# A change to a kernel

A Trainium2 kernel in Tile. Each change is traced through the code before it is run; then its result is given, and at the end why.

## The inputs

The reference program's inputs, by name, type and shape:

~~~text
x: float32 [8, 256, 1024]
ctx_4096: float32 [8, 256, 1024]
L0_attn_q_weight: float32 [1024, 1024]
L0_attn_q_scale: float32 [1024]
L0_attn_k_weight: float32 [256, 1024]
L0_attn_k_scale: float32 [256]
L0_attn_v_weight: float32 [256, 1024]
L0_attn_v_scale: float32 [256]
L0_attn_o_weight: float32 [1024, 1024]
L0_attn_o_scale: float32 [1024]
L0_xattn_Wq_d: float32 [1024, 128]
L0_xattn_W_qk: float32 [128, 1024]
L0_xattn_Wkv_d: float32 [1024, 64]
L0_xattn_Wv_u: float32 [64, 1024]
L0_ffn_U1: float32 [1024, 256]
L0_ffn_V1: float32 [256, 5504]
L0_ffn_U2: float32 [2752, 256]
L0_ffn_V2: float32 [256, 1024]
L0_ffn_b1: float32 [5504]
L0_ffn_b2: float32 [1024]
~~~

## The kernel

This version passes the check below.

~~~python
from contextlib import ExitStack
import numpy as np
import concourse.bass as bass
import concourse.tile as tile
from concourse import mybir
from concourse.masks import make_identity
from concourse._compat import with_exitstack
F32 = mybir.dt.float32
F32R = mybir.dt.float32r
U8 = mybir.dt.uint8
AF = mybir.ActivationFunctionType
ALU = mybir.AluOpType
AX = mybir.AxisListType
PSUM = bass.MemoryType.PSUM
P = 128
FMAX = float(np.finfo(np.float32).max)
@with_exitstack
def decoder_layer(
    ctx: ExitStack,
    tc: tile.TileContext,
    x: bass.AP,
    cx: bass.AP,
    qw: bass.AP,
    qs: bass.AP,
    kw: bass.AP,
    ks: bass.AP,
    vw: bass.AP,
    vs: bass.AP,
    ow: bass.AP,
    os_: bass.AP,
    wqd: bass.AP,
    wqk: bass.AP,
    wkvd: bass.AP,
    wvu: bass.AP,
    u1: bass.AP,
    v1: bass.AP,
    u2: bass.AP,
    v2: bass.AP,
    b1: bass.AP,
    b2: bass.AP,
    out: bass.AP,
):
    nc = tc.nc
    B, S, E = x.shape
    NT = B * S // P
    TB = S // P
    EC = E // P
    H, KVH, HD = 32, 8, 32
    KVD = KVH * HD
    XH, XD = 16, 64
    R = u1.shape[1]
    RC = R // P
    INTER = u2.shape[0]
    NF = (INTER + P - 1) // P
    FULL = INTER // P
    LAST = INTER - FULL * P
    xf = x.rearrange("b (t p) e -> (b t) p e", p=P)
    cf = cx.rearrange("b (t p) e -> (b t) p e", p=P)
    of = out.rearrange("b (t p) e -> (b t) p e", p=P)
    const = ctx.enter_context(tc.tile_pool(name="const", bufs=1, side="left"))
    stat = ctx.enter_context(tc.tile_pool(name="stat", bufs=1, side="left"))
    small = ctx.enter_context(tc.tile_pool(name="small", bufs=4, side="left"))
    dram = ctx.enter_context(tc.tile_pool(name="dram", bufs=1, space=bass.MemoryType.DRAM))
    wt = ctx.enter_context(tc.tile_pool(name="weights", bufs=1, side="right"))
    psA = ctx.enter_context(tc.tile_pool(name="psA", bufs=2, space=PSUM))
    psB = ctx.enter_context(tc.tile_pool(name="psB", bufs=1, space=PSUM))
    pss = ctx.enter_context(tc.tile_pool(name="pss", bufs=4, space=PSUM))
    pso = ctx.enter_context(tc.tile_pool(name="pso", bufs=1, space=PSUM))
    xin = ctx.enter_context(tc.tile_pool(name="x_in", bufs=4, side="left"))
    wk_ = ctx.enter_context(tc.tile_pool(name="work", bufs=1, side="left"))
    ident = const.tile([P, P], F32, name="ident")
    make_identity(nc, ident)
    ones = const.tile([P, P], F32, name="ones")
    nc.gpsimd.memset(ones, 1.0)
    mhalf = const.tile([P, TB], F32, name="mhalf")
    nc.gpsimd.memset(mhalf, -0.5)
    sel = const.tile([8, TB, P], F32, name="sel")
    nc.gpsimd.memset(sel, 1.0)
    for t in range(TB):
        nc.gpsimd.affine_select(
            sel[:, t, :], sel[:, t, :], [[1, P]], ALU.is_ge, 0.0,
            base=4 * t * 32, channel_multiplier=-32,
        )
        nc.gpsimd.affine_select(
            sel[:, t, :], sel[:, t, :], [[-1, P]], ALU.is_ge, 0.0,
            base=31 - 4 * t * 32, channel_multiplier=32,
        )
    x1 = dram.tile([NT, P, E], F32, name="x1")
    x2 = dram.tile([NT, P, E], F32, name="x2")
    dve, act = nc.vector.tensor_copy, nc.scalar.copy
    turn = [0]
    def bank(shape, name):
        turn[0] += 1
        if turn[0] % 3 == 1:
            return psB.tile(shape, F32, tag="psB", name=name)
        return psA.tile(shape, F32, tag="psA", name=name)
    def moments(mv, j, xs):
        st = small.tile([P, 2, 6], F32, tag="st", name="st")
        for h in range(2):
            nc.vector.bn_stats(st[:, h, :], xs[:, h * 512 : (h + 1) * 512])
        nc.vector.bn_aggr(mv[:, j, :], st.rearrange("p a b -> p (a b)"))
    def inv_std(rs, mv):
        nc.gpsimd.tensor_scalar_add(rs, mv[:, :, 1], 1e-5)
        nc.gpsimd.tensor_tensor(rs, rs, mhalf[:, : rs.shape[1]], ALU.pow)
    idle, credit = [], [0.0]
    def need(st):
        while not st.ready:
            idle.pop(0)()
    def statistics(st, mv, rs, tiles, first=False):
        st.ready = False
        def piece(j, h):
            if h == 0:
                st.six = small.tile([P, 2, 6], F32, tag="st", name="st")
            nc.vector.bn_stats(st.six[:, h, :], tiles[j][:, h * 512 : (h + 1) * 512])
            if h == 1:
                nc.vector.bn_aggr(mv[:, j, :], st.six.rearrange("p a b -> p (a b)"))
                if j == TB - 1:
                    inv_std(rs, mv)
                    st.ready = True
        pieces = [lambda j=j, h=h: piece(j, h) for j in range(TB) for h in range(2)]
        idle[:] = pieces + idle if first else idle + pieces
    mv2 = [stat.tile([P, TB, 2], F32, name=f"mv2_{b}") for b in range(B)]
    rs2 = [stat.tile([P, TB], F32, name=f"rs2_{b}") for b in range(B)]
    mv3 = [stat.tile([P, TB, 2], F32, name=f"mv3_{b}") for b in range(B)]
    rs3 = [stat.tile([P, TB], F32, name=f"rs3_{b}") for b in range(B)]
    def normed_half(x_, mv, rs, h):
        xn = wk_.tile([P, 512], F32, tag="xn", name="xn", bufs=2)
        nc.vector.tensor_scalar(
            xn, x_[:, h * 512 : (h + 1) * 512], mv, rs, ALU.subtract, ALU.mult
        )
        return xn
    def four_T(src, name):
        ps = bank([P, 4, P], name)
        for k in range(4):
            nc.tensor.transpose(ps[:, k, :], src[:, k * P : (k + 1) * P], ident)
        return ps
    class State:
        pass
    later, ripe = [], []
    def settle():
        now = list(ripe)
        ripe[:] = later
        later.clear()
        for f in now:
            f()
    class Part:
        def __init__(self, us, main, ahead=None):
            self.us, self.main, self.todo = us, main, ahead
        def ahead(self):
            if self.todo is not None:
                self.todo()
                self.todo = None
    queue = []
    def run_part():
        settle()
        p = queue.pop(0)
        p.ahead()
        if queue:
            queue[0].ahead()
        p.main()
        credit[0] += p.us
        while idle and credit[0] > 1.7:
            credit[0] -= 1.7
            idle.pop(0)()
        if not idle:
            credit[0] = 0.0
    qT_w = [wt.tile([P, EC, P], F32R, tag=f"qw{c}", name=f"qT_w{c}") for c in range(EC)]
    kT_w = wt.tile([P, EC, KVD], F32R, tag="kw", name="kT_w")
    vT_w = wt.tile([P, EC, KVD], F32R, tag="vw", name="vT_w")
    oT_w = wt.tile([P, EC, E], F32R, tag="ow", name="oT_w")
    v_sc = wt.tile([P, KVD], F32, tag="v_sc", name="v_sc")
    o_sc = wt.tile([P, E], F32, tag="o_sc", name="o_sc")
    def load_x(b):
        out = []
        for t in range(TB):
            xs = xin.tile([P, E], F32, tag="xin", name="xs")
            nc.sync.dma_start(xs, xf[b * TB + t])
            out.append(xs)
        return out
    xb, xr = {}, {}
    prow = wk_.tile([20, P], F32, tag="z", name="prow", bufs=2)
    for gh in range(2):
        nc.sync.dma_start(
            prow[gh * 4 : (gh + 1) * 4, :].rearrange("r (j d) -> r j d", d=HD),
            qs[gh * 512 : (gh + 1) * 512].rearrange("(j r d) -> r j d", j=4, r=4),
        )
    nc.sync.dma_start(prow[8:10, :], ks.rearrange("(c p) -> c p", p=P))
    nc.sync.dma_start(prow[10:12, :], vs.rearrange("(c p) -> c p", p=P))
    nc.sync.dma_start(prow[12:20, :], os_.rearrange("(c p) -> c p", p=P))
    pcol = wt.tile([P, 20], F32, name="pcol")
    ps = bank([P, 20], "ps_p")
    nc.tensor.transpose(ps, prow, ident[:20, :20])
    nc.vector.tensor_copy(pcol, ps)
    scol = wt.tile([P, 20], F32, name="scol")
    blocks = []
    def block(put, t, col, w, q=False, o=False):
        a = State()
        a.put, a.t, a.col, a.rows, a.q, a.o = put, t, col, w, q, o
        blocks.append(a)
    def columns(dst, t):
        return lambda e0: dst[:, e0 : e0 + 4, t * P : (t + 1) * P]
    for t in range(2):
        block(columns(kT_w, t), t, 8 + t, kw)
    for c in range(2):
        block(columns(qT_w[c], 0), c, c, qw, q=True)
    for t in range(2):
        block(columns(vT_w, t), t, 10 + t, vw)
    for c in range(2, EC):
        block(columns(qT_w[c], 0), c, c, qw, q=True)
    for t in range(EC):
        block(columns(oT_w, t), t, 12 + t, ow, o=True)
    room = ["oh1a", "oh1b", "ol1a", "ol1b", "oh0b", "ol0b", "oh0a", "ol0a"]
    where = room + room[:6] + room[:4] + room[:2]
    after = {}
    for i in range(len(room), len(where)):
        last = max(k for k in range(i) if where[k] == where[i])
        after.setdefault(last, []).append(i)
    def weight_load(i):
        a = blocks[i]
        a.w = wk_.tile([P, E], F32, tag=where[i], name="w")
        if a.q:
            gh, r = a.t // 4, a.t % 4
            for j in range(4):
                r0 = ((gh * 4 + j) * 4 + r) * HD
                nc.sync.dma_start(a.w[j * HD : (j + 1) * HD, :], a.rows[r0 : r0 + HD, :])
        elif a.o:
            rows = a.rows[a.t * P : (a.t + 1) * P, :]
            for c in range(EC):
                nc.sync.dma_start(
                    a.w[:, c * P : (c + 1) * P].rearrange("p (j d) -> p j d", d=HD),
                    rows.rearrange("p (g j r d) -> p g r j d", g=2, j=4, r=4)[:, c // 4, c % 4],
                )
        else:
            nc.sync.dma_start(a.w, a.rows[a.t * P : (a.t + 1) * P, :])
    def weight_sum(i):
        a = blocks[i]
        total = small.tile([P, 1], F32, tag="rs", name="total")
        nc.vector.tensor_reduce(total, a.w, AX.X, ALU.add, apply_absolute_value=True)
        s = small.tile([P, 1], F32, tag="s", name="s")
        nc.vector.tensor_scalar(s, total, 1.0 / E, 1e-8, ALU.mult, ALU.max)
        nc.gpsimd.tensor_scalar_mul(total, total, 0.0)
        nc.gpsimd.tensor_add(s, s, total)
        nc.gpsimd.tensor_mul(scol[:, a.col : a.col + 1], s, pcol[:, a.col : a.col + 1])
    def weight_turn(i):
        a = blocks[i]
        for h in range(2):
            nc.scalar.activation(
                a.put(4 * h), four_T(a.w[:, h * 512 : (h + 1) * 512], "ps_w"), AF.Sign
            )
    def weight_next(i):
        weight_turn(i)
        weight_sum(i)
        for k in after.get(i, []):
            weight_load(k)
    def scale_part(col0, n, dst):
        box = {}
        def ahead():
            box["dg"] = wk_.tile([P, n, P], F32, tag="xn", name="dg", bufs=2)
            for k in range(n):
                nc.gpsimd.tensor_scalar_mul(
                    box["dg"][:, k, :], ident, scol[:, col0 + k : col0 + k + 1]
                )
        def main():
            ps = bank([P, n, P], "ps_d")
            for k in range(n):
                nc.tensor.matmul(ps[:, k, :], ones, box["dg"][:, k, :], start=True, stop=True)
            nc.vector.tensor_copy(dst, ps.rearrange("p k c -> p (k c)"))
        return Part(0.3 * n, main, ahead)
    def weight(i):
        return Part(1.1, lambda: weight_next(i))
    def split(hi, lo, src):
        nc.scalar.copy(hi, src)
        nc.vector.tensor_sub(lo, src, hi)
    def nan_to_num(dst, y, shape, then):
        fin = wk_.tile(shape, U8, tag="fin", name="fin", bufs=2)
        tmp = wk_.tile(shape, F32, tag="z", name="tmp", bufs=2)
        nc.vector.tensor_scalar(dst, y, 0.0, 1e6, ALU.max, ALU.min)
        nc.gpsimd.tensor_scalar(tmp, y, 0.0, -1e6, ALU.min, ALU.max)
        nc.gpsimd.tensor_add(dst, dst, tmp)
        nc.vector.tensor_scalar(fin, y, 0.0, 0.0, ALU.mult, ALU.is_equal)
        def finish():
            nc.vector.copy_predicated(dst, fin, y)
            if then is not None:
                then()
        later.append(finish)
    def ln_parts(st, b):
        def ahead(q):
            t, h = q // 2, q % 2
            need(st)
            st.xn = getattr(st, "xn", {})
            st.xn[q] = normed_half(xb[b][t], st.mv[:, t, 0:1], st.rs[:, t : t + 1], h)
        def main(q):
            t, h = q // 2, q % 2
            if q == 0:
                st.xh = wk_.tile([P, EC, S], F32R, tag="xh", name="xh")
                st.xl = wk_.tile([P, EC, S], F32R, tag="xl", name="xl")
            ps = four_T(st.xn.pop(q), "ps_t")
            e4, t4 = slice(h * 4, (h + 1) * 4), slice(t * P, (t + 1) * P)
            split(st.xh[:, e4, t4], st.xl[:, e4, t4], ps)
        return [Part(0.5, lambda q=q: main(q), lambda q=q: ahead(q)) for q in range(2 * TB)]
    def ln_moments(st, b):
        st.mv = small.tile([P, TB, 2], F32, tag="mv1", name="mv1")
        st.rs = small.tile([P, TB], F32, tag="rs1", name="rs1")
        statistics(st, st.mv, st.rs, xb[b], first=True)
    def proj_T(st, w, col0, dst, then=None):
        box = {}
        def main(i):
            if i == 0:
                box["ps"] = bank([P, 2, S], "ps_q")
                box["y"] = wk_.tile([P, 2, S], F32, tag="y", name="y", bufs=2)
            ps, y = box["ps"], box["y"]
            for e in range(EC):
                for x_ in (st.xh, st.xl):
                    nc.tensor.matmul(
                        ps[:, i, :],
                        w(i, e),
                        x_[:, e, :],
                        start=(e == 0 and x_ is st.xh),
                        stop=(e == EC - 1 and x_ is st.xl),
                    )
            if i == 1:
                for k in range(2):
                    nc.scalar.activation(
                        y[:, k, :], ps[:, k, :], AF.Copy,
                        scale=scol[:, col0 + k : col0 + k + 1],
                    )
                nan_to_num(dst(), y, [P, 2, S], then)
        return [Part(2.0, lambda i=i: main(i)) for i in range(2)]
    def first_chunk(st, w, col, dst, scale=None):
        ps = bank([P, S], "ps_q1")
        for e in range(EC):
            for x_ in (st.xh, st.xl):
                nc.tensor.matmul(
                    ps, w(e), x_[:, e, :],
                    start=(e == 0 and x_ is st.xh),
                    stop=(e == EC - 1 and x_ is st.xl),
                )
        y = wk_.tile([P, S], F32, tag="y", name="y1", bufs=2)
        nc.scalar.activation(y, ps, AF.Copy, scale=scol[:, col : col + 1])
        fin = wk_.tile([P, S], U8, tag="fin", name="fin", bufs=2)
        tmp = wk_.tile([P, S], F32, tag="z", name="tmp", bufs=2)
        nc.vector.tensor_scalar(dst, y, 0.0, 1e6, ALU.max, ALU.min)
        nc.vector.tensor_scalar(tmp, y, 0.0, -1e6, ALU.min, ALU.max)
        nc.vector.tensor_scalar(fin, y, 0.0, 0.0, ALU.mult, ALU.is_equal)
        nc.vector.tensor_add(dst, dst, tmp)
        nc.vector.copy_predicated(dst, fin, y)
        if scale is not None:
            nc.vector.tensor_scalar_mul(dst, dst, scale)
    def q_parts(st, c0):
        return proj_T(
            st, lambda i, e: qT_w[c0 + i][:, e, :], c0, lambda: st.qT[:, c0 : c0 + 2, :]
        )
    K_SCALE = float(1.0 / np.sqrt(np.float32(HD)))
    def k_parts(st):
        def dst():
            st.kT = wk_.tile([P, 2, S], F32, tag="kT", name="kT", bufs=2)
            st.qT = wk_.tile([P, EC, S], F32, tag="qT", name="qT", bufs=2)
            return st.kT
        def then():
            nc.vector.tensor_scalar_mul(st.kT, st.kT, K_SCALE)
        return proj_T(st, lambda i, e: kT_w[:, e, i * P : (i + 1) * P], 8, dst, then)
    def v_parts(st):
        box = {}
        def main(t):
            if t == 0:
                box["ps"] = bank([P, TB, KVD], "ps_v")
                box["y"] = wk_.tile([P, TB, KVD], F32, tag="y", name="y", bufs=2)
            ps, y = box["ps"], box["y"]
            for e in range(EC):
                for x_ in (st.xh, st.xl):
                    nc.tensor.matmul(
                        ps[:, t, :],
                        x_[:, e, t * P : (t + 1) * P],
                        vT_w[:, e, :],
                        start=(e == 0 and x_ is st.xh),
                        stop=(e == EC - 1 and x_ is st.xl),
                    )
            if t == TB - 1:
                for k in range(TB):
                    nc.vector.tensor_mul(y[:, k, :], ps[:, k, :], v_sc)
                st.v = wk_.tile([P, TB, KVD], F32, tag="v", name="v", bufs=2)
                nan_to_num(st.v, y, [P, TB, KVD], None)
        return [Part(2.0, lambda t=t: main(t)) for t in range(TB)]
    def o_parts(st, t, h):
        b = st.b
        g = b * TB + t
        box = {}
        def main(half):
            if half == 0:
                box["ps"] = bank([P, 512], "ps_o")
            ps = box["ps"]
            for c in range(half * EC // 2, (half + 1) * EC // 2):
                for o_ in (st.oh, st.ol):
                    nc.tensor.matmul(
                        ps,
                        o_[c // 4][:, c % 4, t * P : (t + 1) * P],
                        oT_w[:, c, h * 512 : (h + 1) * 512],
                        start=(c == 0 and o_ is st.oh),
                        stop=(c == EC - 1 and o_ is st.ol),
                    )
            if half:
                y = wk_.tile([P, 512], F32, tag="y", name="y", bufs=2)
                nc.vector.tensor_mul(y, ps, o_sc[:, h * 512 : (h + 1) * 512])
                z = wk_.tile([P, 512], F32, tag="z", name="z", bufs=2)
                def then():
                    xs = xr[b][t][:, h * 512 : (h + 1) * 512]
                    nc.gpsimd.tensor_add(xs, xs, z)
                    if h == 1:
                        later.append(leave)
                def leave():
                    nc.gpsimd.dma_start(x1[g], xr[b][t])
                    if t == TB - 1:
                        statistics(xts[b], mv2[b], rs2[b], xr[b])
                nan_to_num(z, y, [P, 512], then)
        return [Part(2.0, lambda i=i: main(i)) for i in range(2)]
    def turned(p):
        ps = bank([P, TB, S], "ps_pt")
        for k in range(TB):
            for t in range(TB):
                nc.tensor.transpose(
                    ps[:, k, t * P : (t + 1) * P], p[:, t, k * P : (k + 1) * P], ident
                )
        pT = wk_.tile([P, TB, S], F32, tag="pT", name="pT", bufs=4)
        nc.scalar.copy(pT, ps)
        return pT
    class Self:
        def __init__(self, st, c):
            self.st, self.c = st, c
        def scores(self):
            st, c = self.st, self.c
            s = [pss.tile([P, TB, S], F32, tag="pss", name="s") for _ in range(4)]
            for t in range(TB):
                for j in range(4):
                    p0 = 32 * j
                    nc.tensor.matmul(
                        s[j][:, t, :],
                        st.qT[p0 : p0 + 32, c, t * P : (t + 1) * P],
                        st.kT[p0 : p0 + 32, c // 4, :],
                        start=True,
                        stop=True,
                    )
            return s
        def sums(self):
            self.po = pso.tile([P, 2, S], F32, tag="pso", name="po")
            nc.tensor.transpose(self.po[:8, 1, :P], self.sm.rearrange("p t j -> p (t j)"), ident)
            self.rT = wk_.tile([8, P], F32, tag="rT", name="rT")
            nc.vector.tensor_copy(self.rT, self.po[:8, 1, :P])
        def weighted(self, pTs):
            for k in range(TB):
                for j in range(4):
                    g, p0 = 4 * (self.c // 4) + j, 32 * j
                    nc.tensor.matmul(
                        self.po[p0 : p0 + 32, 0, :],
                        self.st.v[:, k, g * HD : (g + 1) * HD],
                        pTs[j][:, k, :],
                        start=(k == 0),
                        stop=(k == TB - 1),
                    )
        def early(self):
            for t in range(TB):
                nc.tensor.matmul(
                    self.po[:, 1, t * P : (t + 1) * P], sel[:, t, :], self.rT,
                    start=True, stop=True,
                )
            self.rb = wk_.tile([P, S], F32, tag="rb", name="rb")
            nc.scalar.copy(self.rb, self.po[:, 1, :])
        def late(self):
            st, c = self.st, self.c
            if c == 0:
                i = st.b % 2
                st.oh, st.ol = [
                    [wk_.tile([P, 4, S], F32R, tag=f"{n}{i}{h}", name=n) for h in "ab"]
                    for n in ("oh", "ol")
                ]
            nc.vector.tensor_mul(self.rb, self.po[:, 0, :], self.rb)
            split(st.oh[c // 4][:, c % 4, :], st.ol[c // 4][:, c % 4, :], self.rb)
    class Cross:
        def __init__(self, st, c):
            self.st, self.c = st, c
        def scores(self):
            st, c = self.st, self.c
            s = [pss.tile([P, TB, S], F32, tag="pss", name="s") for _ in range(4)]
            for i in range(2):
                for t in range(TB):
                    for j in range(2):
                        p0 = XD * j
                        nc.tensor.matmul(
                            s[2 * i + j][:, t, :],
                            st.cqk[p0 : p0 + XD, 2 * c + i, t * P : (t + 1) * P],
                            st.ckv[p0 : p0 + XD, :],
                            start=True,
                            stop=True,
                        )
            return s
        def sums(self):
            pass
        def weighted(self, pTs):
            self.po = pso.tile([P, 2, S], F32, tag="pso", name="po")
            for i in range(2):
                for k in range(TB):
                    for j in range(2):
                        nc.tensor.matmul(
                            self.po[XD * j : XD * (j + 1), i, :],
                            self.st.ckvT[:, k, :],
                            pTs[2 * i + j][:, k, :],
                            start=(k == 0),
                            stop=(k == TB - 1),
                        )
        def early(self):
            self.ol = wk_.tile([P, 2, S], F32, tag=("oh0a", "oh0b")[self.c % 2], name="ol")
            nc.vector.tensor_copy(self.ol, self.po)
        def late(self):
            ps = bank([P, TB, 4 * XD], "ps_o")
            for t in range(TB):
                for i in range(2):
                    nc.tensor.matmul(
                        ps[:, t, i * P : (i + 1) * P],
                        self.ol[:, i, t * P : (t + 1) * P],
                        xw.wvu[:, 2 * self.c + i, :],
                        start=True,
                        stop=True,
                    )
            y = wk_.tile([P, TB, 4 * XD], F32, tag="y", name="y", bufs=2)
            nc.vector.tensor_mul(
                y.rearrange("p t (h d) -> p (t h) d", h=4),
                ps.rearrange("p t (h d) -> p (t h) d", h=4),
                self.sm.rearrange("p t h -> p (t h)").unsqueeze(2).to_broadcast([P, 4 * TB, XD]),
            )
            for t in range(TB):
                xs = self.st.x[t][:, self.c * 4 * XD : (self.c + 1) * 4 * XD]
                nc.gpsimd.tensor_add(xs, xs, y[:, t, :])
    def step(cur, prev, parts, extra=None):
        s = cur.scores()
        nm = small.tile([P, 4, TB], F32, tag="nm", name="nm")
        cur.sm = small.tile([P, TB, 4], F32, tag="sm", name="sm")
        due = prev.prev if prev is not None else None
        if due is not None:
            due.early()
        pTs = []
        for j in range(4):
            nc.vector.tensor_reduce(nm[:, j, :], s[j], AX.X, ALU.max, negate=True)
            if prev is not None:
                pTs.append(turned(prev.p[j]))
        for p in queue[: min(parts, 2)]:
            p.ahead()
        if due is not None:
            due.late()
        cur.p, cur.prev = [], prev
        exps = []
        def exp(j, t):
            if t == 0:
                cur.p.append(wk_.tile([P, TB, S], F32, tag="p", name="p", bufs=4))
            nc.scalar.activation(
                cur.p[j][:, t, :], s[j][:, t, :], AF.Exp,
                bias=nm[:, j, t : t + 1], accum_out=cur.sm[:, t, j : j + 1],
            )
        exps = [(j, t) for j in range(4) for t in range(TB)]
        pe, sc = 0.0, 1.0
        for k in range(parts):
            pe += queue[0].us
            while exps and sc < pe:
                exp(*exps.pop(0))
                sc += 0.49
            run_part()
            if k == 0 and prev is not None:
                prev.sums()
            if k == 0 and extra is not None:
                extra()
        for e in exps:
            exp(*e)
        if not parts:
            if prev is not None:
                prev.sums()
            if extra is not None:
                extra()
        nc.vector.reciprocal(cur.sm, cur.sm)
        if prev is not None:
            prev.weighted(pTs)
            prev.prev = None
        return cur
    xw = State()
    xs_of = {}
    def cross_weights():
        w = wt.tile([P, 2, E], F32, tag="kw", name="w_down")
        xw.wqd = w[:, 0, :].rearrange("p (e l) -> p e l", e=EC)
        xw.wkvd = w[:, 1, :].rearrange("p (e a l) -> p e a l", e=EC, a=2)
        w = wt.tile([P, 2, E], F32, tag="vw", name="w_up")
        xw.wqk = w[:, 0, :]
        xw.wvu = w[:, 1, :].rearrange("p (i c) -> p i c", i=EC)
        nc.gpsimd.memset(w[:, 1, :], 0.0)
        nc.sync.dma_start(xw.wqd, wqd.rearrange("(e p) l -> p e l", p=P))
        nc.sync.dma_start(xw.wqk, wqk)
        for i in range(2):
            nc.sync.dma_start(xw.wkvd[:, :, i, :], wkvd.rearrange("(e p) l -> p e l", p=P))
        for j in range(2):
            nc.sync.dma_start(
                xw.wvu[XD * j : XD * (j + 1), :, XD * j : XD * (j + 1)],
                wvu.rearrange("l (i j d) -> l i j d", j=2, d=XD)[:, :, j, :],
            )
    def cross_x(st):
        st.x = []
        if st.b >= 3:
            need(fbs[(st.b - 3) // 2].half[(st.b - 3) % 2])
        for t in range(TB):
            xs = wt.tile([P, E], F32, tag=f"qw{2 * (st.b % 3) + t}", name="x1t")
            nc.sync.dma_start(xs, x1[st.b * TB + t])
            st.x.append(xs)
    def cross_c(st):
        st.c = []
        for t in range(TB):
            c = wt.tile([P, E], F32, tag=f"qw{6 + t}", name="c")
            nc.sync.dma_start(c, cf[st.b * TB + t])
            st.c.append(c)
    def ctx_parts(st, copies):
        def main(q):
            t, h = q // 2, q % 2
            if q == 0:
                st.cT = wk_.tile([P, EC, S], F32, tag="xh", name="cT")
            ps = four_T(st.c[t][:, h * 512 : (h + 1) * 512], "ps_c")
            copies[h](st.cT[:, h * 4 : (h + 1) * 4, t * P : (t + 1) * P], ps)
        return [Part(0.5, lambda q=q: main(q)) for q in range(2 * TB)]
    def ckv_part(st):
        def main():
            ps = bank([P, S], "ps_k")
            for e in range(EC):
                nc.tensor.matmul(
                    ps,
                    xw.wkvd[:, e].rearrange("p a l -> p (a l)"),
                    st.cT[:, e, :],
                    start=(e == 0),
                    stop=(e == EC - 1),
                )
            both = wk_.tile([P, 2, S], F32, tag="kT", name="ckv", bufs=2)
            st.ckv = both[:, 0, :]
            st.ckvT = both[:, 1, 0:P].rearrange("p (k l) -> p k l", k=TB)
            nc.vector.tensor_copy(st.ckv, ps)
        return [Part(3.5, main)]
    def ckvT_part(st):
        def main():
            ps = bank([P, TB, XD], "ps_kt")
            for k in range(TB):
                nc.tensor.transpose(
                    ps[:, k, :], st.ckv[0:XD, k * P : (k + 1) * P], ident[0:XD, 0:XD]
                )
            nc.vector.tensor_copy(st.ckvT, ps)
        return [Part(0.3, main)]
    def lnx_parts(st):
        def ahead(q):
            t, h = q // 2, q % 2
            need(st)
            st.xn = getattr(st, "xn", {})
            st.xn[q] = normed_half(st.x[t], mv2[st.b][:, t, 0:1], rs2[st.b][:, t : t + 1], h)
        def main(q):
            t, h = q // 2, q % 2
            if q == 0:
                st.xT = wk_.tile([P, EC, S], F32, tag="xl", name="xT")
            ps = four_T(st.xn.pop(q), "ps_t")
            dve(st.xT[:, h * 4 : (h + 1) * 4, t * P : (t + 1) * P], ps)
        return [Part(0.5, lambda q=q: main(q), lambda q=q: ahead(q)) for q in range(2 * TB)]
    def cq_part(st):
        def main():
            ps = bank([P, S], "ps_q")
            for e in range(EC):
                nc.tensor.matmul(
                    ps, xw.wqd[:, e, :], st.xT[:, e, :], start=(e == 0), stop=(e == EC - 1)
                )
            st.cq = wk_.tile([P, S], F32, tag="v", name="cq", bufs=2)
            nc.vector.tensor_scalar_mul(st.cq, ps, 1.0 / 8.0)
        return [Part(3.5, main)]
    def cqk_parts(st, copies):
        def main(i):
            if i == 0:
                st.cqk = wk_.tile([P, EC, S], F32, tag="qT", name="cqk", bufs=2)
            ps = bank([P, 2, S], "ps_qk")
            for k in range(2):
                c = 2 * i + k
                nc.tensor.matmul(
                    ps[:, k, :], xw.wqk[:, c * P : (c + 1) * P], st.cq, start=True, stop=True
                )
            copies[i % 2](st.cqk[:, 2 * i : 2 * i + 2, :], ps)
        return [Part(0.9, lambda i=i: main(i)) for i in range(EC // 2)]
    def x_leave(st):
        for t in range(TB):
            nc.gpsimd.dma_start(x2[st.b * TB + t], st.x[t])
        statistics(fbs[st.b // 2].half[st.b % 2], mv3[st.b], rs3[st.b], st.x)
    BT = 2 * TB
    W = BT * P
    NB = NT // BT
    fw = State()
    def v1_of(r, i, f, n):
        if r == 0:
            return fw.v1a[:, i * INTER + f * P : i * INTER + f * P + n]
        return fw.v1b[i][f // 8][:, (f % 8) * P : (f % 8) * P + n]
    def ffn_load_a():
        w = wt.tile([P, EC * E], F32, tag="ow", name="w_ffn")
        fw.v1a = w[:, 0 : 2 * INTER]
        fw.u1 = w[:, 2 * INTER : 2 * INTER + EC * R].rearrange("p (e r) -> p e r", e=EC)
        nc.sync.dma_start(fw.u1, u1.rearrange("(e p) r -> p e r", p=P))
        nc.sync.dma_start(fw.v1a, v1[0:P, :])
        fw.b2 = wt.tile([P, E], F32, tag="o_sc", name="b2_sb")
        nc.sync.dma_start(fw.b2, b2.partition_broadcast(P))
    def ffn_load_b():
        tags = ["oh1a", "oh1b", "ol1a", "ol1b", "ol0a", "ol0b"]
        fw.v1b = []
        for i in range(2):
            row = []
            for k in range(3):
                n = min(1024, INTER - k * 1024)
                w = wk_.tile([P, 1024], F32, tag=tags[i * 3 + k], name="v1b")
                c0 = i * INTER + k * 1024
                nc.sync.dma_start(w[:, 0:n], v1[P : 2 * P, c0 : c0 + n])
                row.append(w)
            fw.v1b.append(row)
    def ffn_bias_load():
        fw.b1_row = wk_.tile([2 * NF, P], F32, tag="rT", name="b1_row")
        nc.gpsimd.memset(fw.b1_row, 0.0)
        for i in range(2):
            nc.sync.dma_start(
                fw.b1_row[i * NF : i * NF + FULL, :],
                b1[i * INTER : i * INTER + FULL * P].rearrange("(c p) -> c p", p=P),
            )
            if LAST:
                nc.sync.dma_start(
                    fw.b1_row[i * NF + FULL : i * NF + FULL + 1, 0:LAST],
                    b1[i * INTER + FULL * P : (i + 1) * INTER].unsqueeze(0),
                )
    def ffn_bias():
        ps = bank([P, 2 * NF], "ps_b")
        nc.tensor.transpose(ps, fw.b1_row, ident[: 2 * NF, : 2 * NF])
        fw.b1 = wt.tile([P, 2 * NF], F32, tag="v_sc", name="b1_col")
        nc.vector.tensor_copy(fw.b1, ps)
    fw.u2 = []
    def u2_load(k, tile):
        w = tile.rearrange("p (f r) -> p f r", r=R)
        f0 = 4 * k
        n = min(4, FULL - f0)
        nc.sync.dma_start(
            w[:, 0:n, :], u2[f0 * P : (f0 + n) * P, :].rearrange("(f p) r -> p f r", p=P)
        )
        if LAST and f0 + n == FULL and n < 4:
            nc.sync.dma_start(w[0:LAST, n, :], u2[FULL * P : INTER, :])
        fw.u2.append(w)
    def ffn_load_u2():
        for k in range(4):
            u2_load(k, xin.tile([P, E], F32, tag="xin", name="u2_sb"))
    def ffn_load_end():
        for k in range(4, (NF + 3) // 4):
            u2_load(k, wk_.tile([P, E], F32, tag=("oh0a", "oh0b")[k - 4], name="u2_sb"))
    def ffn_load_v2():
        fw.v2 = wt.tile([P, RC, E], F32, tag="kw", name="v2_sb")
        for r in range(RC):
            nc.sync.dma_start(fw.v2[:, r, :], v2[r * P : (r + 1) * P, :])
    fbs = []
    for i in range(NB):
        fb = State()
        fb.i = i
        fb.half = [State(), State()]
        fbs.append(fb)
    def ffn_x(fb):
        while idle:
            idle.pop(0)()
        fb.x = []
        for j in range(BT):
            xs = wt.tile([P, E], F32, tag=f"qw{4 * ((fb.i + 1) % 2) + j}", name="x2t")
            nc.sync.dma_start(xs, x2[fb.i * BT + j])
            fb.x.append(xs)
    def head_parts(fb):
        def ahead(q):
            j, h = q // 2, q % 2
            b = fb.i * 2 + j // TB
            need(fb.half[j // TB])
            fb.xn = getattr(fb, "xn", {})
            fb.xn[q] = normed_half(
                fb.x[j], mv3[b][:, j % TB, 0:1], rs3[b][:, j % TB : j % TB + 1], h
            )
        def main(q):
            j, h = q // 2, q % 2
            if q == 0:
                fb.xT = [
                    wk_.tile([P, 4, W], F32, tag="qT", name="xT0", bufs=2),
                    wk_.tile([P, 4, W], F32, tag="xl", name="xT1"),
                ]
            ps = psA.tile([P, 4, P], F32, tag="psA", name="ps_t")
            xn = fb.xn.pop(q)
            for k in range(4):
                nc.tensor.transpose(ps[:, k, :], xn[:, k * P : (k + 1) * P], ident)
            (dve if h else act)(fb.xT[h][:, :, j * P : (j + 1) * P], ps)
        def factor(r):
            if r == 0:
                if fb.i % 2 == 0:
                    fb.pT = wk_.tile([P, RC, W], F32, tag="xh", name="pT")
                else:
                    fb.pT = fw.late[:, 0:RC, :]
            ps = psA.tile([P, W], F32, tag="psA", name="ps_p")
            for e in range(EC):
                nc.tensor.matmul(
                    ps,
                    fw.u1[:, e, r * P : (r + 1) * P],
                    fb.xT[e // 4][:, e % 4, :],
                    start=(e == 0),
                    stop=(e == EC - 1),
                )
            (dve if r else act)(fb.pT[:, r, :], ps)
        return [Part(0.5, lambda q=q: main(q), lambda q=q: ahead(q)) for q in range(2 * BT)] + [
            Part(7.0, lambda r=r: factor(r)) for r in range(RC)
        ]
    def hidden(fb, f):
        n = P if f < FULL else LAST
        hs = []
        for i in range(2):
            ps = pss.tile([P, W], F32, tag="pss", name="ps_h")
            for r in range(RC):
                nc.tensor.matmul(
                    ps[:n],
                    v1_of(r, i, f, n),
                    fb.pT[:, r, :],
                    start=(r == 0),
                    stop=(r == RC - 1),
                )
            hs.append(ps)
        bg = fw.b1[:n, f : f + 1]
        bu = fw.b1[:n, NF + f : NF + f + 1]
        sg = wk_.tile([P, W], F32, tag="p", name="sg", bufs=4)
        nc.scalar.activation(sg[:n], hs[0][:n], AF.Sigmoid, bias=bg)
        nc.vector.scalar_tensor_tensor(sg[:n], hs[0][:n], bg, sg[:n], ALU.add, ALU.mult)
        ac = wk_.tile([P, W], F32, tag="pT", name="ac", bufs=4)
        nc.vector.scalar_tensor_tensor(ac[:n], hs[1][:n], bu, sg[:n], ALU.add, ALU.mult)
        return ac, n
    def down(fb, f, ac, n):
        if f == 0:
            fb.zs = [
                pso.tile([P, W], F32, tag="pso", name="ps_z0"),
                psB.tile([P, W], F32, tag="psB", name="ps_z1"),
            ]
        for r in range(RC):
            nc.tensor.matmul(
                fb.zs[r],
                fw.u2[f // 4][:n, f % 4, r * P : (r + 1) * P],
                ac[:n],
                start=(f == 0),
                stop=(f == NF - 1),
            )
        if f == NF - 1:
            fb.zT = fw.late[:, RC : 2 * RC, :]
            for r, copy in enumerate((dve, act)):
                copy(fb.zT[:, r, :], fb.zs[r])
    def tail(fb, j):
        for h in range(E // 512):
            ps = psA.tile([P, 512], F32, tag="psA", name="ps_o")
            for r in range(RC):
                nc.tensor.matmul(
                    ps,
                    fb.zT[:, r, j * P : (j + 1) * P],
                    fw.v2[:, r, h * 512 : (h + 1) * 512],
                    start=(r == 0),
                    stop=(r == RC - 1),
                )
            y = wk_.tile([P, 512], F32, tag="y", name="y", bufs=2)
            nc.vector.tensor_add(y, ps, fw.b2[:, h * 512 : (h + 1) * 512])
            xs = fb.x[j][:, h * 512 : (h + 1) * 512]
            nc.gpsimd.tensor_add(xs, xs, y)
        nc.sync.dma_start(of[fb.i * BT + j], fb.x[j])
    sts, xts = [], []
    for b in range(B):
        for l in (sts, xts):
            st = State()
            st.b = b
            l.append(st)
    def mixed(a, b):
        out = []
        for i in range(max(len(a), len(b))):
            out += a[i : i + 1] + b[i : i + 1]
        return out
    def o_all(st):
        return [o_parts(st, t, h) for t in range(TB) for h in range(2)]
    def self_plan(b):
        st = sts[b]
        if b == 0:
            nxt = sts[1]
            v0 = v_parts(st)
            ln, k, v = ln_parts(nxt, 1), k_parts(nxt), v_parts(nxt)
            return [
                [weight(4), weight(5), v0[0], scale_part(10, 2, v_sc)]
                + [weight(6), v0[1], weight(7)],
                mixed(q_parts(st, 2) + q_parts(st, 4), [weight(8), weight(9), weight(10)]),
                mixed(q_parts(st, 6), [weight(11), weight(12)]),
                ln[:2] + [weight(13)] + ln[2:],
                mixed(k, [weight(14), weight(15)]),
                mixed(v, [weight(16), weight(17)]),
                mixed(q_parts(nxt, 0), [weight(18), scale_part(12, 4, o_sc[:, 0:512])])
                + [weight(19)],
                mixed(q_parts(nxt, 2), [scale_part(16, 4, o_sc[:, 512:1024])]),
            ]
        o = o_all(sts[b - 1])
        if b + 1 < B:
            nxt = sts[b + 1]
            ln = ln_parts(nxt, b + 1)
            return [
                q_parts(st, 4) + q_parts(st, 6),
                mixed(o[0], ln[:2]),
                mixed(o[1], ln[2:]),
                k_parts(nxt),
                o[2] + v_parts(nxt),
                o[3],
                q_parts(nxt, 0),
                q_parts(nxt, 2),
            ]
        x0 = xts[0]
        ln = lnx_parts(x0)
        return [
            q_parts(st, 4) + q_parts(st, 6),
            o[0],
            o[1],
            mixed(o[2], ln[:2]),
            mixed(o[3], ln[2:]),
            ctx_parts(x0, (dve, act)) + ckv_part(x0),
            cq_part(x0) + ckvT_part(x0),
            cqk_parts(x0, (dve, act)),
        ]
    o7 = []
    def cross_plan(b):
        if b + 1 == B:
            hp = head_parts(fbs[0])
            return [hp[0:4], hp[4:8], hp[8:9], hp[9:10]]
        x_ = xts[b + 1]
        o = o_all(sts[B - 1]) if b == 0 else o7
        o7[:] = o
        c, ln = ctx_parts(x_, (dve, act)), lnx_parts(x_)
        k, q, t, u = ckv_part(x_), cq_part(x_), ckvT_part(x_), cqk_parts(x_, (dve, act))
        if b == 0:
            return [c + k, mixed(o[0], ln[:2]), ln[2:] + q, t + u + o[1]]
        return [c + ln[:2], k + ln[2:], q + (o[b + 1] if b < 3 else []), t + u]
    def self_extra(b, c):
        if b == 0 and c == 1:
            return lambda: ln_moments(sts[1], 1)
        if b + 2 < B and c == EC - 1:
            return lambda: ln_moments(sts[b + 2], b + 2)
    def cross_extra(b, c):
        if c == 2 and b:
            return lambda: x_leave(xts[b - 1])
        if b == 4 and c == 1:
            return ffn_bias
    def self_loads(b, c):
        if c == 0 and b and b - 1 not in xr:
            xr[b - 1] = load_x(b - 1)
        if c == 4 and b + 2 < B:
            xb[b + 2] = load_x(b + 2)
        if b == B - 2 and c == 6:
            cross_weights()
        if b == B - 1:
            if c == 1:
                cross_x(xts[0])
                cross_c(xts[0])
            if c == 2:
                cross_x(xts[1])
                xr[b] = load_x(b)
    def cross_loads(b, c):
        if c == 1 and b + 2 < B:
            cross_c(xts[b + 2])
        if c == 3 and b + 2 < B:
            cross_x(xts[b + 2])
        if c == 0:
            if b == 0:
                cross_c(xts[1])
            if b == 2:
                ffn_load_a()
            if b == 3:
                ffn_load_b()
                ffn_bias_load()
            if b == 4:
                ffn_load_u2()
        if b == B - 2 and c == 3:
            ffn_x(fbs[0])
            ffn_load_v2()
    with tc.manual_schedule(
        engines={
            mybir.EngineType.PE,
            mybir.EngineType.DVE,
            mybir.EngineType.Activation,
            mybir.EngineType.Pool,
            mybir.EngineType.SP,
        }
    ):
        st = sts[0]
        xb[0] = load_x(0)
        for i in range(len(room)):
            weight_load(i)
        ln_moments(st, 0)
        need(st)
        weight_turn(0)
        st.xh = wk_.tile([P, EC, S], F32R, tag="xh", name="xh")
        st.xl = wk_.tile([P, EC, S], F32R, tag="xl", name="xl")
        lo = []
        for q in range(2 * TB):
            t, h = q // 2, q % 2
            xn = wk_.tile([P, 512], F32, tag="p", name="xn0", bufs=4)
            nc.vector.tensor_scalar(
                xn, xb[0][t][:, h * 512 : (h + 1) * 512],
                st.mv[:, t, 0:1], st.rs[:, t : t + 1], ALU.subtract, ALU.mult,
            )
            ps = pss.tile([P, 4, P], F32, tag="pss", name="ps_t")
            for k in range(4):
                nc.tensor.transpose(ps[:, k, :], xn[:, k * P : (k + 1) * P], ident)
            e4, t4 = slice(h * 4, (h + 1) * 4), slice(t * P, (t + 1) * P)
            nc.scalar.copy(st.xh[:, e4, t4], ps)
            lo.append((st.xl[:, e4, t4], ps, st.xh[:, e4, t4]))
        for a in lo:
            nc.vector.tensor_sub(*a)
        weight_turn(1)
        for i in range(2):
            weight_sum(i)
        for i in range(2):
            for k in after.get(i, []):
                weight_load(k)
        st.kT = wk_.tile([P, 2, S], F32, tag="kT", name="kT", bufs=2)
        st.qT = wk_.tile([P, EC, S], F32, tag="qT", name="qT", bufs=2)
        for i in range(2):
            first_chunk(
                st, lambda e: kT_w[:, e, i * P : (i + 1) * P], 8 + i, st.kT[:, i, :], K_SCALE
            )
            weight_next(2 + i)
        for i in range(2):
            first_chunk(st, lambda e: qT_w[i][:, e, :], i, st.qT[:, i, :])
        xb[1] = load_x(1)
        prev = None
        for kind, sts_, plan, loads, extra, n in (
            (Self, sts, self_plan, self_loads, self_extra, EC),
            (Cross, xts, cross_plan, cross_loads, cross_extra, XH // 4),
        ):
            for b in range(B):
                ps_ = plan(b)
                for p in ps_:
                    queue.extend(p)
                for c in range(n):
                    loads(b, c)
                    prev = step(kind(sts_[b], c), prev, len(ps_[c]), extra(b, c))
        pairs = [(fb, f) for fb in fbs for f in range(NF)]
        acs = {}
        def hidden_next(n):
            acs[n] = hidden(*pairs[n])
        prev.prev.early()
        pTs = [turned(p) for p in prev.p]
        prev.prev.late()
        fw.late = None
        hidden_next(0)
        prev.weighted(pTs)
        hidden_next(1)
        prev.early()
        prev.late()
        ffn_load_end()
        fw.late = wt.tile([P, 2 * RC, W], F32, tag="vw", name="late")
        settle()
        settle()
        lag = 2
        for n in range(2, len(pairs) + lag):
            fb, f = pairs[n] if n < len(pairs) else (None, n)
            if fb is not None:
                hidden_next(n)
                if fb.i == 0 and f == 3:
                    x_leave(xts[B - 1])
                elif idle:
                    idle.pop(0)()
                if fb.i + 1 < NB:
                    if f == 6:
                        ffn_x(fbs[fb.i + 1])
                    if f == 8:
                        hp = head_parts(fbs[fb.i + 1])
                        queue.extend(hp)
                        queue[0].ahead()
                    if 9 <= f < 9 + len(hp):
                        run_part()
            m = n - lag
            down(*pairs[m], *acs.pop(m))
            if fb is not None and fb.i and 2 <= f < 2 + BT:
                tail(fbs[fb.i - 1], f - 2)
        for j in range(BT):
            tail(fbs[NB - 1], j)
_INS = [
    "x", "ctx_4096",
    "L0_attn_q_weight", "L0_attn_q_scale", "L0_attn_k_weight", "L0_attn_k_scale",
    "L0_attn_v_weight", "L0_attn_v_scale", "L0_attn_o_weight", "L0_attn_o_scale",
    "L0_xattn_Wq_d", "L0_xattn_W_qk", "L0_xattn_Wkv_d", "L0_xattn_Wv_u",
    "L0_ffn_U1", "L0_ffn_V1", "L0_ffn_U2", "L0_ffn_V2", "L0_ffn_b1", "L0_ffn_b2",
]
_OUTS = [((8, 256, 1024), "float32")]
def kernel(**inputs):
    import numpy as _np
    import concourse.bacc as _bacc
    import concourse.tile as _tile
    from concourse import mybir as _mybir
    from concourse.bass_utils import run_bass_kernel_spmd as _run
    nc = _bacc.Bacc("TRN2", target_bir_lowering=False, num_devices=1)
    arrays, args = {}, []
    for name in _INS:
        a = _np.ascontiguousarray(inputs[name])
        arrays[f"in_{name}_dram"] = a
        args.append(nc.dram_tensor(f"in_{name}_dram", a.shape, _mybir.dt.from_np(a.dtype), kind="ExternalInput").ap())
    for i, (shape, dtype) in enumerate(_OUTS):
        dt = _mybir.dt.from_np(_np.dtype(dtype))
        args.append(nc.dram_tensor(f"out_{i}_dram", shape, dt, kind="ExternalOutput").ap())
    with _tile.TileContext(nc) as tc:
        decoder_layer(tc, *args)
    r = _run(nc, [arrays], core_ids=[0])
    got = tuple(r.results[0][f"out_{i}_dram"] for i in range(len(_OUTS)))
    return got[0]
~~~

## The check

Each version is built for the chip and then run in the instruction-level simulator with its race detector on. The run must end, and the outputs must be finite and agree with the reference within bounds. A version can fail by a data race, a semaphore race, a deadlock, NaN or inf, wrong values, a read of memory that it has not written, or a refusal by the build. The simulator fills memory that was never written with NaN and refuses most reads of bytes that still belong to an earlier tile. Tile gives a tile its slot at its first write; tiles of one tag take their slots in the order in which the code first writes them, while other ready work may be reordered; a deadlock over slots is found when the kernel is built.

## Change 1, to the kernel above

~~~diff
--- before.py
+++ after.py
@@ -74,17 +74,6 @@
     nc.gpsimd.memset(ones, 1.0)
     mhalf = const.tile([P, TB], F32, name="mhalf")
     nc.gpsimd.memset(mhalf, -0.5)
-    sel = const.tile([8, TB, P], F32, name="sel")
-    nc.gpsimd.memset(sel, 1.0)
-    for t in range(TB):
-        nc.gpsimd.affine_select(
-            sel[:, t, :], sel[:, t, :], [[1, P]], ALU.is_ge, 0.0,
-            base=4 * t * 32, channel_multiplier=-32,
-        )
-        nc.gpsimd.affine_select(
-            sel[:, t, :], sel[:, t, :], [[-1, P]], ALU.is_ge, 0.0,
-            base=31 - 4 * t * 32, channel_multiplier=32,
-        )
     x1 = dram.tile([NT, P, E], F32, name="x1")
     x2 = dram.tile([NT, P, E], F32, name="x2")
     dve, act = nc.vector.tensor_copy, nc.scalar.copy
@@ -442,9 +431,17 @@
             return s
         def sums(self):
             self.po = pso.tile([P, 2, S], F32, tag="pso", name="po")
-            nc.tensor.transpose(self.po[:8, 1, :P], self.sm.rearrange("p t j -> p (t j)"), ident)
-            self.rT = wk_.tile([8, P], F32, tag="rT", name="rT")
-            nc.vector.tensor_copy(self.rT, self.po[:8, 1, :P])
+            for t in range(TB):
+                nc.tensor.transpose(
+                    self.po[:4, 1, t * P : (t + 1) * P], self.sm[:, t, :], ident
+                )
+            self.rT = wk_.tile([4, S], F32, tag="rT", name="rT")
+            nc.vector.tensor_copy(self.rT, self.po[:4, 1, :])
+            self.rb = wk_.tile([P, S], F32, tag="rb", name="rb")
+            nc.sync.dma_start(
+                self.rb.rearrange("(j d) q -> j d q", d=HD),
+                self.rT.unsqueeze(1).to_broadcast([4, HD, S]),
+            )
         def weighted(self, pTs):
             for k in range(TB):
                 for j in range(4):
@@ -457,13 +454,7 @@
                         stop=(k == TB - 1),
                     )
         def early(self):
-            for t in range(TB):
-                nc.tensor.matmul(
-                    self.po[:, 1, t * P : (t + 1) * P], sel[:, t, :], self.rT,
-                    start=True, stop=True,
-                )
-            self.rb = wk_.tile([P, S], F32, tag="rb", name="rb")
-            nc.scalar.copy(self.rb, self.po[:, 1, :])
+            pass
         def late(self):
             st, c = self.st, self.c
             if c == 0:
~~~

### Trace

1. The hunks in order.
 - Hunk 1 removes `sel`, a const tile of TB*P*4 = 1024 bytes per partition, and its memset and selects on GpSimd.
 - Hunk 2 rewrites `Self.sums`: two transposes of [128, 4] into `self.po[:4, 1, ...]`, `rT` becomes [4, 256], and `rb` (tag "rb", one slot) is now written by `nc.sync.dma_start` from a broadcast of `rT`.
 - Hunk 3 empties `Self.early`: two matmuls and a scalar copy go. `late` still reads `self.rb`.

2. Is `sel` still named anywhere? Its only use was in the removed `early`. Const loses 1024 bytes, and `rT` grows from 512 to 1024, with `b1_row` sharing its tag. Space closes.

3. Are the transposes right? `sm` is [P, TB, 4], so `self.sm[:, t, :]` is [128, 4] and gives [4, 128], at columns t*128 of half 1. With t = 0, 1 all 256 columns are written before `tensor_copy(self.rT, self.po[:4, 1, :])`. `sm` already had its reciprocal at the end of its own step. The bank is 2 KiB, and `po` holds it alone. `weighted` later starts groups in half 0, clearing bits only; half 1 has nothing left to accumulate. This closes.

4. Are the values right? Partition j of `rT` is head j at all 256 queries; `rb` needs it on partitions 32j to 32j+31. The logical mapping agrees with what `sel` made.

5. Is the DMA destination legal? `self.rb.rearrange("(j d) q -> j d q", d=HD)` has dim 0 stepping 32 partitions, count 4, and dim 1 stepping one partition, count 32. The Trainium skill's DMA page says that an SBUF-side pattern whose non-leading dim steps whole partitions builds and runs but mis-addresses on the chip, because the partition comes from dim 0 only. That is a genuine hardware fault: most of `rb` would not get its values and data would land past the row. The page says it builds; how the simulator treats it is not printed. It stays open as a possible fault at run time, so the build side must be examined first.

6. Is the one "rb" slot free in time? In a step, `due.late()` reads the older `rb` before `prev.sums()` first writes the next one. `split` in `late` is its last reader. Program order is sound for this tag, and for `rT`, whose reader is the preceding DMA.

7. The DMA joins the SP queue. `manual_schedule` lists SP, DVE, PE, Activation and Pool, so each keeps its written order. Formerly SP carried only loads, which could wait for a slot that a later-written DVE instruction frees. Now `late` on DVE needs an SP instruction. Is any load written before an `rb` DMA whose slot is freed only after the matching `late`?

8. Early trips of "xin", four slots, two tiles per load. `xb[0]` and `xb[1]` fill all four. At b=0, c=4 `xb[2]` takes the slots of `xb[0]`, done in the prologue. At b=1, c=0 `xr[0]` takes those of `xb[1]`, last read by `ln` in plan entry 3 of b=0. At b=1, c=4 `xb[3]` takes those of `xb[2]`, read in entries 1 and 2 of b=1. All releases precede these loads, so the first sixteen steps show no wait of this kind. The weight loads likewise follow `weight_turn` and `weight_sum` of the block whose tag they take.

9. Middle trip, b=2, c=0: `xr[b - 1] = load_x(b - 1)` loads `xr[1]`. Live are `xr[0]` and `xb[3]`. `xb[3]` is still needed by `ln_parts` of b=2, entries 1 and 2, so `xr[1]` needs the slots of `xr[0]`. Who reads `xr[0]` last?
 - `o[3]` runs at b=1, c=5. Its `finish` is appended to `later` by the second part.
 - At c=6 the first `settle` makes it ripe, and the second runs it; `then` appends `leave`.
 - At c=7 the first `settle` makes `leave` ripe; the second runs it. `leave` calls `statistics(xts[b], mv2[b], rs2[b], xr[b])`, which only puts four `bn_stats` pieces on `idle`.

10. When are those pieces issued? At b=1, c=7 the `extra` after the first part calls `ln_moments(sts[3], 3)`, putting four pieces in `idle`. The second part's `settle` appends the four pieces of `xr[0]` behind them. Credit goes from 0 to 2.0, one piece goes, 0.3 is left. So `idle` holds 3 + 4 = 7 pieces when `loads(2, 0)` writes the loads of `xr[1]` on SP.
 Step (2, 0) has `q_parts(st, 4) + q_parts(st, 6)`, four parts of 2.0: credit 2.3, 2.6, 2.9, 3.2 before each pop, one pop each. Four go: three for `sts[3]`, one for `xr[0]`. Three `bn_stats` reads of `xr[0]` remain, including both of tile 1.

11. The new wait in that trip. In step (2, 0), after part 0, `prev.sums()` writes the DMA of `rb` for (1, 7). It is behind the `xr[1]` loads on SP, and the second of them cannot take the slot of `xr[0][1]` before the last piece on `xr[0][1]`.
 In step (2, 1), `due` is (1, 7). `due.late()` writes `nc.vector.tensor_mul(self.rb, self.po[:, 0, :], self.rb)` before the `run_part` loop. Does an `ahead` before it flush the pieces? `queue[:2]` is an `o` part with no `ahead` and an `ln` part whose `need(st)` concerns `sts[3]`, already ready, so it pops nothing. The three pieces follow the multiply on DVE.

12. The circle: the multiply waits for the `rb` DMA; that DMA stands behind the load of `xr[1]` tile 1 on SP; that load waits for the slot of `xr[0]` tile 1; its last `bn_stats` stands behind the multiply on DVE. Could another slot serve? The four are `xr[0]` and `xb[3]`, and `xb[3]` is itself read by `ln` parts in steps (2, 1) and (2, 2), the remaining ones also after the multiply. No escape. In the old kernel `rb` was written by `nc.scalar.copy`, so the load could wait while DVE went on.

13. Weighing. The slot cycle is fixed by the written orders of SP and DVE and holds on every schedule; it is found when the kernel is built, before anything is simulated. The partition-stepping destination of step 5 would matter only at run time, or earlier if the builder refused that pattern, which the Trainium skill says it does not. The forecast is a deadlock over the "xin" slots at b=2.

Verdict before the run: it deadlocks (chance of passing: 4 in 100).

### Result

The version deadlocked.

~~~text
DeadlockException: Deadlock detected!
Tile xs_2882 (needed by I-2883, InstDMACopy from kernel.py::166) is waiting for a slot of tag 'xin' of pool 'x_in' (bufs=4); all of that tag's slots are held by xs_1828, xs_1830, xs_2377, xs_2379.
Tile po_3128 (needed by I-3129, InstMatmult from kernel.py::435) is waiting for a slot of tag 'pso' of pool 'pso' (bufs=1); all of that tag's slots are held by po_2960.
If the tiles on a line above must be live at the same time, raise bufs= for their tag or give some of them another tag.
  line 1092, in kernel: with _tile.TileContext(nc) as tc:
~~~

## Trying a fix

Steps 9 to 12 found it. xs_2882 is a load of xr[1]; holders xs_1828 and xs_1830 are xr[0], xs_2377 and xs_2379 xb[3]. po_3128 waits because po_2960 needs the blocked `late`. The broadcast leaves SP; step 5's partition-stepping destination is mended too, through DRAM.

~~~diff
--- before.py
+++ after.py
@@ -439,8 +439,10 @@
             nc.vector.tensor_copy(self.rT, self.po[:4, 1, :])
             self.rb = wk_.tile([P, S], F32, tag="rb", name="rb")
-            nc.sync.dma_start(
-                self.rb.rearrange("(j d) q -> j d q", d=HD),
-                self.rT.unsqueeze(1).to_broadcast([4, HD, S]),
-            )
+            rD = dram.tile([4, S], F32, tag="rD", name="rD")
+            nc.gpsimd.dma_start(rD[:, :], self.rT)
+            for j in range(4):
+                nc.gpsimd.dma_start(
+                    self.rb[j * HD : (j + 1) * HD, :], rD[j].partition_broadcast(HD)
+                )
         def weighted(self, pTs):
             for k in range(TB):
~~~

On Pool the five DMAs stand behind no load of `xr[1]`, so `late` can run and the last `bn_stats` frees its slot. Each destination is 32 consecutive partitions, and the source form is that of `b2`. A new risk is a Pool wait that closes another circle. The slots of `rT` and `rb` are released by earlier-written instructions, so it seems small. Chance of passing: 85 in 100.

The patched version passed the check.

The run confirms that with the broadcast on Pool the instructions can be ordered and the values agree; the patched version was not run on a chip. It cures the fault rather than quieting the check. It gives up the direct SBUF copy for a trip through `rD`, on which Pool waits. The Activation queue, which carries none of these loads, may have been another place. No run tested the old destination on another queue, so whether the new destination was needed to pass is not shown.

## Why change 1 failed

The rule is read from the code, and the messages agree with it: under `tc.manual_schedule` each listed engine keeps its written order, and "xin" has four slots. An SP load may wait for a reader written later, as long as nothing before that reader needs work queued behind the load. Before the change `nc.scalar.copy(self.rb, self.po[:, 1, :])` kept SP out of the chain.

On a chip. The build stops while the instructions are being ordered, so no program exists and nothing reaches a chip.

The trace in hindsight. One sentence of step 7 is false: SP did not formerly carry only loads, since `tail` stores the outputs with `nc.sync.dma_start(of[fb.i * BT + j], fb.x[j])`. Those stores are written after all the attention steps, so they have no part in this cycle. Steps 9 to 12 decided it; the 3 + 4 = 7 pieces and one pop per part at credits 2.3, 2.6, 2.9 and 3.2 hold. Steps 11 and 12 follow the load of tile 1, yet one piece on `xr[0]` tile 0 also remains, so the first load waits already: the message names both tiles of `xr[0]` as holders and no tile of `xr[1]`. The result settles that the cycle forms while instructions are ordered. The fault suspected in step 5, the destination `"(j d) q -> j d q"`, was never simulated; the patched version writes 32 consecutive partitions per DMA and does not have it.

To carry over. When an on-chip copy becomes a DMA on a queue that also carries tile loads, check whether any earlier-written load there waits for a slot whose last reader can run only after the copy's consumer, for example because it is written after that consumer on the same engine.
